# A change to a kernel

A Trainium2 kernel in raw Bass. Each change is traced through the code before it is run; then its result is given, and at the end why.

## The inputs

From the reference program:

~~~python
kernel_name = 'mk_adaln_d1_jaxref_r8_3658cc'
_drawn_inputs = setup_inputs
def setup_inputs(seed: int=0):
    np.random.seed(seed)
    _w = jnp.asarray
    def _L0_attn_setup():
        import jax, jax.numpy as jnp
        import numpy as np
        N_HEAD = 16
        EPS = 1e-06
        def _linear_attention(q, k, v):
            B, H, D = (q.shape[1], q.shape[2], q.shape[3])
            def step(carry, qkv_t):
                S, z = carry
                qt, kt, vt = qkv_t
                S = S + kt[..., :, None] * vt[..., None, :]
                z = z + kt
                num = jnp.einsum('bhi,bhij->bhj', qt, S)
                den = jnp.sum(qt * z, axis=-1, keepdims=True)
                return ((S, z), num / (den + EPS))
            S0 = jnp.zeros((B, H, D, D), q.dtype)
            z0 = jnp.zeros((B, H, D), q.dtype)
            _, y = jax.lax.scan(step, (S0, z0), (q, k, v))
            return y
        key = jax.random.key(seed)
        k1, k2, k3 = jax.random.split(key, 3)
        B, T, C = (2, 256, 128)
        x = jax.random.normal(k1, (B, T, C), dtype=jnp.float32)
        w_attn = jax.random.normal(k2, (C, 3 * C), dtype=jnp.float32) * 0.02
        w_proj = jax.random.normal(k3, (C, C), dtype=jnp.float32) * 0.02
        return {'x': x, 'w_attn': w_attn, 'w_proj': w_proj}
    _L0_attn_in = _L0_attn_setup()
    def _L0_ffn_setup():
        import jax, jax.numpy as jnp
        import numpy as np
        D = 128
        H = 512
        E = 8
        B, N = (2, 256)
        key = jax.random.key(seed)
        ks = jax.random.split(key, 5)
        x = jax.random.normal(ks[0], (B, N, D), dtype=jnp.float32)
        W1 = jax.random.normal(ks[1], (E, D, H), dtype=jnp.float32) / np.sqrt(D)
        W2 = jax.random.normal(ks[2], (E, H, D), dtype=jnp.float32) / np.sqrt(H)
        Wg = jax.random.normal(ks[3], (D, E), dtype=jnp.float32) / np.sqrt(D)
        bg = jax.random.normal(ks[4], (E,), dtype=jnp.float32) * 0.01
        return {'x': x, 'W1': W1, 'W2': W2, 'Wg': Wg, 'bg': bg}
    _L0_ffn_in = _L0_ffn_setup()
    _L0_c = _w((lambda *s: np.random.randn(*s).astype(np.float32) * 0.05)(2, 128))
    _L0_wmod = _w((lambda *s: np.random.randn(*s).astype(np.float32) * 0.05)(128, 6 * 128) * 128 ** (-0.5))
    _d = {'L0_attn_x': _L0_attn_in['x'], 'L0_attn_w_attn': _L0_attn_in['w_attn'], 'L0_attn_w_proj': _L0_attn_in['w_proj'], 'L0_ffn_W1': _L0_ffn_in['W1'], 'L0_ffn_W2': _L0_ffn_in['W2'], 'L0_ffn_Wg': _L0_ffn_in['Wg'], 'L0_ffn_bg': _L0_ffn_in['bg'], 'L0_c': _L0_c, 'L0_wmod': _L0_wmod}
    _x0 = _d['L0_attn_x']
    _d['L0_attn_x'] = jax.random.normal(jax.random.fold_in(jax.random.key(seed), 1), (2, 2048, 128), dtype=_x0.dtype)
    del _x0
    return _d
def setup_inputs(seed=0):
    import zlib
    import numpy as np
    out = dict(_drawn_inputs(seed))
    spreads = {}
    factors = {'L0_attn_w_attn': 8.0, 'L0_attn_w_proj': 8.0, 'L0_ffn_bg': 3.051}
    for name, (base, spread) in spreads.items():
        noise = np.random.default_rng([zlib.crc32(name.encode()), seed]).standard_normal(out[name].shape)
        drawn = base * np.exp(spread * noise) if base else spread * noise
        out[name] = jnp.asarray(drawn.astype(out[name].dtype))
    for name, factor in factors.items():
        out[name] = (out[name] * factor).astype(out[name].dtype)
    return out
~~~

## The kernel

This version passes the check below. Parts that the changes do not touch are left out, as marked.

~~~python
from contextlib import ExitStack
import concourse.bass as bass
from concourse import mybir
F32 = mybir.dt.float32
I32 = mybir.dt.int32
ALU = mybir.AluOpType
ACT = mybir.ActivationFunctionType
AX = mybir.AxisListType
B, T, C = 2, 2048, 128
HEADS, HD = 16, 8
# ... lines 11 to 16 stand in the diff
L = 64
HC = HID // P
SLOT_TILES = NT + E - 1
EXPERT_TILES = NT + 1
REGION = EXPERT_TILES * P
CHUNKS = GT * P // L
QUADS = 4
ROW = 2 * C + 8
# ... lines 25 to 28 left out
EPS = 1e-5
DEN_EPS = 1e-6
MOD_MIN = 0.25
def wait_ge(eng, sem, value):
    if not isinstance(value, int) or value > 0:
        eng.wait_ge(sem, value)
class Count:
    def __init__(self, eng, sem, before=0):
        self.eng, self.sem, self.before, self.n = eng, sem, before, 0
    def link(self, *instructions):
        for ins in instructions:
            if ins is not None:
                self.n += 1
                ins.then_inc(self.sem, 1)
        self.eng.wait_ge(self.sem, self.before + self.n)
def build(nc, x, w_attn, w_proj, w1, w2, wg, bg, c, wmod, out):
    sorted_rows = nc.dram_tensor("sorted_rows", ((E * EXPERT_TILES + 1) * P, ROW), F32, kind="Internal").ap()
    with ExitStack() as ctx:
        def sb(name, shape, dt=F32):
            return ctx.enter_context(nc.sbuf_tensor(name, shape, dt))
        def sem(name):
            return ctx.enter_context(nc.semaphore(name))
        x_all = sb("x_all", [P, NT, C])
        row_buf = [sb(f"row_buf{n}", [P, GT, ROW]) for n in range(2)]
# ... lines 53 to 55 left out
        wproj = sb("wproj", [P, C])
        wproj_b = sb("wproj_b", [P, B, C])
        wg_sb = sb("wg_sb", [P, E])
        bg_row = sb("bg_row", [1, E])
        bg_bc = sb("bg_bc", [P, E])
        wmod_sb = sb("wmod_sb", [P, 6 * C])
        c_col = sb("c_col", [P, B])
        c_exp = sb("c_exp", [P, B])
        c_silu = sb("c_silu", [P, B])
        c_bc = sb("c_bc", [P, B, P])
        sa_col = sb("sa_col", [P, B])
        ca1_col = sb("ca1_col", [P, B])
        mod_bc = sb("mod_bc", [P, B, 4, C])
        gate_a = sb("gate_a", [P, B, 2, C])
        gate_s = sb("gate_s", [P, B, 2, C])
        ident = sb("ident", [P, P])
        ones = sb("ones", [P, P])
        zeros = sb("zeros", [P, ROW])
        upper = sb("upper", [P, P])
        block = sb("block", [P, P])
        block_b = sb("block_b", [P, B, P])
        quad_head = sb("quad_head", [P, QUADS])
# ... lines 78 to 81 left out
        stats = sb("stats", [P, NT, 6])
        mean = sb("mean", [P, NT])
        var = sb("var", [P, NT])
        diff = sb("diff", [P, NT])
        root = sb("root", [P, NT])
        rstd, shift = sb("rstd", [P, NT]), sb("shift", [P, NT])
        minus_half = sb("minus_half", [P, GT])
        stats2 = sb("stats2", [P, GT, 6])
        mean2, diff2, var2, guess2, newton2, rstd2 = (
            sb(n, [P, GT]) for n in ("mean2", "diff2", "var2", "guess2", "newton2", "rstd2"))
# ... lines 92 to 106 left out
        den = sb("den", [P, GT * HEADS])
# ... lines 108 to 112 left out
        h2_t = sb("h2_t", [P, GT * P])
# ... lines 114 to 145 left out
        gb_diff = sb("gb_diff", [P, C])
        bank = [ctx.enter_context(nc.psum_tensor(f"bank{n}", [P, 512], F32)) for n in range(8)]
        F0, F1, F2, S0, S1, ST, Y0, Y1 = bank
        score_bank, y_bank = [S0, S1], [Y0, Y1]
        LOGIT, RANK, TOTAL = (F0[:, i * GT * E:(i + 1) * GT * E] for i in range(3))
        x_in = [sem(f"x_in{g}") for g in range(G)]
# ... lines 152 to 158 stand in the diff
        q_mm, k_mm, v_mm, kt_mm, den_mm = (sem(n) for n in ("q_mm", "k_mm", "v_mm", "kt_mm", "den_mm"))
        eq_ready, ek_ready, q_ready, k_ready, qm_ready = (
            sem(n) for n in ("eq_ready", "ek_ready", "q_ready", "k_ready", "qm_ready"))
        v_ready, kn_ready, kq_ready, qz_ready, inv_ready, inv_mm, rden_ready = (
            sem(n) for n in ("v_ready", "kn_ready", "kq_ready", "qz_ready", "inv_ready", "inv_mm", "rden_ready"))
        score_mm, probs_ready = sem("score_mm"), sem("probs_ready")
        kv_mm, state_ready, y_mm, y_ready = (sem(n) for n in ("kv_mm", "state_ready", "y_mm", "y_ready"))
        proj_mm, x1_ready = sem("proj_mm"), sem("x1_ready")
        var2_ready, guess2_ready, norm2_ready, centred, plain_ready = (
            sem(n) for n in ("var2_ready", "guess2_ready", "norm2_ready", "centred", "plain_ready"))
        h2_ready, h2t_mm, h2t_ready, logit_mm, onehot_ready, rank_mm, slots_ready = (
            sem(n) for n in ("h2_ready", "h2t_mm", "h2t_ready", "logit_mm", "onehot_ready", "rank_mm",
                             "slots_ready"))
        scattered = [sem(f"scattered{n}") for n in range(2)]
        tails_ready, table_ready, closed = sem("tails_ready"), sem("table_ready"), sem("closed")
        row_in = [sem(f"row_in{n}") for n in range(RING)]
        row_mm, col_ready, w1c_ready, w2c_ready, up_mm, gelu_ready, down_mm, gated_ready, yrow_ready = (
            sem(n) for n in ("row_mm", "col_ready", "w1c_ready", "w2c_ready", "up_mm", "gelu_ready", "down_mm",
                             "gated_ready", "yrow_ready"))
        row_out = [sem(f"row_out{n}") for n in range(RING)]
        def close_runs(eng, queue_experts):
            eng.wait_ge(tails_ready, 1)
            for e in queue_experts:
                row = eng.value_load(tail_i[0:1, e:e + 1], min_val=e * REGION, max_val=e * REGION + NT * P)
                eng.dma_start(sorted_rows[bass.ds(row, P)], zeros[:]).then_inc(closed, 16)
# ... lines 184 to 188 left out
        def _(sp):
            with nc.allow_non_contiguous_dma(reason="256 values of c, by column"):
                sp.dma_start(c_col[:], c.rearrange("b c -> c b")).then_inc(c_in, 16)
            sp.dma_start(wmod_sb[:], wmod).then_inc(wmod_in, 16)
            for g in range(G):
                for b in range(B):
                    sp.dma_start(x_all[:, GT * g + 2 * b:GT * g + 2 * b + 2, :], x_v[b, g]).then_inc(x_in[g], 16)
            sp.dma_start(w1_all[:], w1.rearrange("e d h -> d e h")).then_inc(w1_in, 16)
# ... lines 197 to 208 stand in the diff
            for ring in range(RING):
                load(ring, ring)
            with sp.Fori(1, ROUNDS - 1) as k:
                for ring in range(RING):
# ... lines 213 to 215 left out
            for ring in range(RING):
                sp.wait_ge(row_out[ring], 16 * len(range(ring, SLOT_TILES, RING)))
        @blk.gpsimd
        def _(pool):
            chain = Count(pool, pool_chain)
            chain.link(nc.gpsimd.memset(zeros[:], 0.0))
            pool.dma_start(sorted_v[E * EXPERT_TILES], zeros[:]).then_inc(scattered[1], 16)
# ... lines 223 to 232 left out
            nc.gpsimd.affine_select(out=bl, in_=bl, compare_op=ALU.is_ge, fill=0.0, base=HD - 1,
                                    pattern=[[HD, HEADS], [0, HD]], channel_multiplier=-1).then_inc(masks, 1)
            chain.link(nc.gpsimd.memset(causal[:], 1.0))
            for half in range(2):
                rows = slice(L * half, L * half + L)
                nc.gpsimd.affine_select(out=causal[rows], in_=causal[rows], compare_op=ALU.is_ge, fill=0.0, base=0,
                                        pattern=[[0, QUADS], [1, L]], channel_multiplier=-1).then_inc(masks, 1)
                pool.wait_ge(masks, 2 + half)
            for n in range(2):
                nc.gpsimd.memset(v_m[n][:], 0.0).then_inc(masks, 1)
            for n in range(2):
                nc.gpsimd.memset(k_q[n][:], 0.0).then_inc(masks, 1)
            for n in range(2):
                nc.gpsimd.memset(k_n[n][:], 0.0).then_inc(masks, 1)
# ... lines 247 to 254 left out
            nc.gpsimd.iota(iota_tok[:], pattern=[[0, E], [P, NT]], base=0, channel_multiplier=0,
                           allow_small_or_imprecise_dtypes=True).then_inc(masks, 1)
            nc.gpsimd.iota(iota_tile[:], pattern=[[1, ROUNDS * RING], [0, E]], base=0, channel_multiplier=0,
                           allow_small_or_imprecise_dtypes=True).then_inc(masks, 1)
            nc.gpsimd.iota(prefer[:], pattern=[[0, GT], [-1, E]], base=E, channel_multiplier=0,
                           allow_small_or_imprecise_dtypes=True).then_inc(masks, 1)
            nc.gpsimd.iota(counts[:], pattern=[[REGION, E], [0, GT + 1]], base=0, channel_multiplier=0,
                           allow_small_or_imprecise_dtypes=True).then_inc(masks, 1)
            nc.gpsimd.iota(region[:], pattern=[[REGION, E]], base=0, channel_multiplier=0,
                           allow_small_or_imprecise_dtypes=True).then_inc(masks, 1)
# ... lines 265 to 270 stand in the diff
            def route_norm(r, par):
                ready = r + 1 if isinstance(r, int) else pool.to_reg(r + 1)
                x1, h2 = row_buf[par][:, :, C:2 * C], row_buf[par][:, :, 0:C]
                pool.wait_ge(masks, 2)
                pool.wait_ge(norm2_ready, ready)
                nc.gpsimd.tensor_tensor(h2, x1, mean2[:].unsqueeze(2).broadcast_to([P, GT, C]), ALU.subtract
                                        ).then_inc(centred, 1)
                pool.wait_ge(masks, 2)
                pool.wait_ge(centred, ready)
                nc.gpsimd.tensor_tensor(h2, h2, rstd2[:].unsqueeze(2).broadcast_to([P, GT, C]), ALU.mult
                                        ).then_inc(plain_ready, 1)
            def route_scatter(r, par):
                there = r + 1 if isinstance(r, int) else pool.to_reg(r + 1)
                pool.wait_ge(masks, 12)
                pool.wait_ge(slots_ready, there)
                for t in range(GT):
# ... lines 287 to 297 stand in the diff
                pool.wait_ge(yrow_ready, ready)
                pool.indirect_dma_start(out_rows, bass.IndirectOffsetOnAxis(ap=slot_token[ring][:], axis=0),
                                        y_row[ring], None, bounds_check=B * T - 1, oob_is_err=False
                                        ).then_inc(row_out[ring], 16)
            with pool.Fori(0, ROUNDS - 1) as k:
# ... lines 303 to 307 left out
        def _(act):
            act.dma_start(wqkv[:], w_attn).then_inc(wqkv_in, 16)
            act.dma_start(wproj[:], w_proj).then_inc(wproj_in, 16)
            act.dma_start(wg_sb[:], wg).then_inc(wgate_in, 16)
            act.dma_start(bg_row[:], bg.rearrange("(o e) -> o e", o=1)).then_inc(wgate_in, 16)
# ... lines 313 to 323 stand in the diff
                    last = nc.scalar.activation(xhat[:, t:t + 1, :], x_all[:, bass.ds(n, 1), :], ACT.Identity,
                                                bias=shift[:, bass.ds(n, 1)], scale=rstd[:, bass.ds(n, 1)])
                last.then_inc(xhat_ready, 1)
# ... lines 327 to 333 left out
            def front_exp(f, chain):
# ... lines 335 to 338 left out
                act.wait_ge(k_mm, f + 1)
                chain.link(nc.scalar.activation(relu_k[:], F2[:], ACT.Relu, scale=-1.0))
                act.wait_ge(k_ready, f)
# ... lines 342 to 349 stand in the diff
            def front_v(f, par):
                act.wait_ge(v_mm, f + 1)
                nc.scalar.activation(v_n[par][:], F0[:].rearrange("p (n c) -> p n c", n=CHUNKS), ACT.Copy)
                for half in range(2):
                    rows = slice(L * half, L * half + L)
# ... lines 355 to 374 left out
            def front_rden(f, par):
                act.wait_ge(inv_mm, f + 1)
                nc.scalar.activation(rden[par][:], F2[:], ACT.Copy).then_inc(rden_ready, 1)
            def route_turned(r):
                act.wait_ge(h2t_mm, r + 1)
                nc.scalar.activation(h2_t[:], F0[:], ACT.Copy).then_inc(h2t_ready, 1)
            def step(g, par, chain, front=True, norm=True, route=True):
                f, fpar = g + 1, 1 - par
                if front:
                    front_ht(f)
                    front_exp(f, chain)
                    front_v(f, fpar)
                    front_kn(f, fpar)
                if route:
                    route_turned(g - 1)
                if front:
                    masked_q(f, fpar)
# ... lines 392 to 399 stand in the diff
            front_v(0, 0)
            front_norm(1)
            front_kn(0, 0)
            front_rden(0, 0)
            step(0, 0, chain, route=False)
            before = chain.n
            with act.Fori(0, G // 2 - 2) as k:
                step(2 * k + 1, 1, Count(act, act_chain, before + 4 * k))
                step(2 * k + 2, 0, Count(act, act_chain, before + 4 * k + 2))
            chain.n = before + 2 * (G - 4)
            step(G - 3, 1, chain)
            step(G - 2, 0, chain, norm=False)
# ... lines 412 to 417 stand in the diff
                nc.scalar.activation(h_col[par], [F0, F1][par][:, 0:P], ACT.Copy).then_inc(col_ready, 1)
            def hidden(n, par):
                wait_ge(act, down_mm, n - 1)
                act.wait_ge(up_mm, n + 1)
                nc.scalar.activation(gelu[par], [S0, S1][par][:].rearrange("p (k c) -> p k c", k=HC), ACT.Gelu_apprx_tanh).then_inc(gelu_ready, 1)
# ... lines 423 to 432 left out
            with act.Fori(1, ROUNDS - 1) as k:
                experts(k, 0)
            experts(ROUNDS - 1, 1)
        @blk.vector
        def _(dve):
# ... lines 438 to 456 stand in the diff
            chain.link(V.tensor_tensor(c_silu[:], c_col[:], c_exp[:], ALU.mult))
            dve.wait_ge(consts, 2)
# ... lines 459 to 507 stand in the diff
                V.scalar_tensor_tensor(out=q_t[par][:], in0=F1[:], scalar=0.0, in1=exp_q[:], op0=ALU.max,
                                       op1=ALU.add).then_inc(q_ready, 1)
            def front_elu_k(f, par):
                dve.wait_ge(ek_ready, f + 1)
                V.scalar_tensor_tensor(out=k_t[par][:], in0=F2[:], scalar=0.0, in1=exp_k[:], op0=ALU.max,
                                       op1=ALU.add).then_inc(k_ready, 1)
            def first_z_and_rden(chain):
# ... lines 515 to 520 left out
                V.tensor_tensor(qz[:], z_t[0][:], q_t[0][:], ALU.mult).then_inc(qz_ready, 1)
                rden_and_slots(0, 0, 0, chain, True, False)
            def core_probs(g, s, b, quads=range(QUADS)):
                wait_ge(dve, y_mm, 4 * g + 2 * s - 1)
                for q in quads:
                    dve.wait_ge(score_mm, 16 * g + 8 * s + 4 * b + q + 1)
                    V.tensor_tensor(probs[:, s, b, q, :], score_bank[q % 2][:, 0:QUADS * L],
                                    causal[:].rearrange("p a t -> p (a t)"), ALU.mult).then_inc(probs_ready, 1)
            def core_state(g, u):
                dve.wait_ge(kv_mm, 4 * g + u + 1)
# ... lines 531 to 535 left out
            def core_y(g, par, u):
                s, half = u // 2, u % 2
                if u == 0:
                    dve.wait_ge(rden_ready, g + 1)
                dve.wait_ge(y_mm, 4 * g + u + 2)
                r = rden[par][:].rearrange("p (b s h t) -> p b s h t", b=B, s=2, h=2)[:, :, s, half, :]
                V.tensor_tensor(y_n[:, s, :, L * half:L * half + L],
                                y_bank[half][:, 0:2 * L].rearrange("p (b t) -> p b t", b=B), r,
                                ALU.mult).then_inc(y_ready, 1)
            def core_x1(g, par, turn):
                if par:
                    dve.wait_ge(scattered[1], 16 * GT * turn + 16)
                elif not isinstance(g, int) or g:
                    dve.wait_ge(scattered[0], 16 * GT * turn)
# ... lines 550 to 552 left out
                V.tensor_tensor(row_buf[par][:, :, C:2 * C], x_all[:, bass.ds(GT * g, GT), :],
                                F0[:].rearrange("p (t c) -> p t c", t=GT), ALU.add).then_inc(x1_ready, 1)
            def route_stats(r, par, chain):
                dve.wait_ge(x1_ready, r + 2)
                for t in range(GT):
                    last = V.bn_stats(stats2[:, t, :], row_buf[par][:, t, C:2 * C])
# ... lines 559 to 570 stand in the diff
                V.tensor_tensor(h2, h2, mod_bc[:, :, 1, :].unsqueeze(2).broadcast_to([P, B, 2, C]),
                                ALU.add).then_inc(h2_ready, 1)
            def z_and_argmax(f, par, r, chain, front, route):
                def scan(b):
                    return V.tensor_tensor_scan(z_t[par][:, 2 * P * b:2 * P * b + 2 * P],
                                                ones[:, 0:1].broadcast_to([P, 2 * P]),
# ... lines 577 to 579 left out
                if route:
                    dve.wait_ge(logit_mm, r + 1)
# ... lines 582 to 591 left out
                if front:
                    V.tensor_tensor(qz[:], z_t[par][:], q_t[par][:], ALU.mult).then_inc(qz_ready, 1)
# ... lines 594 to 599 left out
            def rden_and_slots(f, r, par, chain, front, route):
# ... lines 601 to 617 left out
                if front:
                    V.tensor_copy(qz[:].rearrange("p (n j) -> p n j", j=HD),
                                  den_inv[:].unsqueeze(2).broadcast_to([P, GT * HEADS, HD])).then_inc(inv_ready, 1)
                if route:
# ... lines 622 to 624 left out
                    chain.link(a)
                    chain.link(V.tensor_reduce(slot_f[:], pick_row[:], AX.X, ALU.add))
                    V.tensor_copy(slot_i[par][:], slot_f[:]).then_inc(slots_ready, 1)
            LINKS = 3 + 3 + 1 + 7 + 7
# ... lines 629 to 635 stand in the diff
                core_y(g, par, 0)
                if route:
                    route_newton(g - 1, chain)
                if front:
                    front_elu_q(f, fpar)
# ... lines 641 to 652 left out
                if front:
                    core_state(g, 4)
                    core_probs(f, 0, 0, FIRST)
                rden_and_slots(f, g - 1, 1 - par, chain, front, route)
                if front:
                    core_probs(f, 0, 0, LAST)
# ... lines 659 to 664 stand in the diff
            front_elu_q(0, 0)
            front_elu_k(0, 0)
            first_z_and_rden(chain)
# ... lines 668 to 675 stand in the diff
                step(2 * k + 2, 0, k + 1, Count(dve, dve_chain, before + 2 * LINKS * k + LINKS))
            chain.n = before + LINKS * (G - 2)
# ... lines 678 to 684 stand in the diff
            chain.link(V.tensor_tensor(cnt[:], place[0:1, :, GT], region[:], ALU.subtract))
            chain.link(V.tensor_tensor(r_cmp[:], cnt[:].unsqueeze(2).broadcast_to([1, E, NT]), iota_tok[:], ALU.is_gt))
            chain.link(V.tensor_reduce(tiles_e[:], r_cmp[:], AX.X, ALU.add))
            chain.link(V.tensor_tensor_scan(tiles_cum[:], ones[0:1, 0:1].broadcast_to([1, E]), tiles_e[:], 0.0,
                                            ALU.mult, ALU.add))
# ... lines 690 to 718 left out
            def finish(n, par, ring, k):
                row = slot_row[ring]
                wait_ge(dve, row_in[ring], 16 * k + 16)
                V.scalar_tensor_tensor(out=gb_sel[par], in0=gb_diff[:], scalar=row[:, 2 * C + 1:2 * C + 2],
                                       in1=mod_bc[:, 0, 3], op0=ALU.mult, op1=ALU.add).then_inc(gated_ready, 1)
# ... lines 724 to 730 left out
                V.tensor_tensor(y_row[ring], y_gated[par], row[:, C:2 * C], ALU.add).then_inc(yrow_ready, 1)
# ... lines 732 to 749 left out
        def _(pe):
            mm = nc.tensor.matmul
            pe.wait_ge(c_ready, 1)
            pe.wait_ge(wmod_in, 16)
            pe.wait_ge(wgate_in, 32)
# ... lines 755 to 770 stand in the diff
                if not isinstance(f, int) or f >= 1:
                    pe.wait_ge(x1_ready, f)
                for t in range(GT):
                    last = nc.tensor.transpose(F0[:, t * P:(t + 1) * P], xhat[:, t, :], ident[:])
                last.then_inc(xt_mm, 1)
            def front_qkv(f):
                pe.wait_ge(ht_ready, f + 1)
                pe.wait_ge(kn_ready, f)
                mm(F1[:], wqkv[:, 0:C], h_t[:], start=True, stop=True).then_inc(q_mm, 1)
                pe.wait_ge(rden_ready, f)
                mm(F2[:], wqkv[:, C:2 * C], h_t[:], start=True, stop=True).then_inc(k_mm, 1)
# ... lines 782 to 806 left out
            def core_scores(g, par, s, b, quads=range(QUADS)):
                t = 2 * b + s
                if s == 0 and b == 0:
                    pe.wait_ge(qm_ready, g + 1)
                    pe.wait_ge(kq_ready, g + 1)
                for q in quads:
                    pe.wait_ge(probs_ready, 16 * g + 8 * s + 4 * b + q + 1)
                    for n in range(2):
                        tok = t * P + n * L
                        for half in range(2):
                            last = mm(score_bank[q % 2][L * half:L * half + L, 2 * L * n:2 * L * n + 2 * L],
                                      k_q[par][:, q, tok:tok + L], q_m[par][:, 2 * half:2 * half + 2, tok:tok + L],
                                      start=True, stop=True)
                    last.then_inc(score_mm, 1)
            def core_across(g, par, u):
                s, half = u // 2, u % 2
                pe.wait_ge(state_ready, 4 * g + u + 1)
                pe.wait_ge(y_ready, 4 * g + u + 1)
                for b in range(B):
                    tok = (2 * b + s) * P + half * L
                    mm(y_bank[half][:, b * L:b * L + L], state[:, half, b, :], q_t[par][:, tok:tok + L],
                       start=(b == 0), stop=False, skip_group_check=True)
                if u == 0:
                    pe.wait_ge(kn_ready, g + 1)
                    pe.wait_ge(v_ready, g + 1)
                for b in range(B):
                    n = 2 * (2 * b + s) + half
                    last = mm(ST[:, b * L:(b + 1) * L], k_n[par][:, n, :], v_n[par][:, n, :], start=False, stop=True, skip_group_check=True)
                last.then_inc(kv_mm, 1)
            def core_within(g, par, u):
                s, half = u // 2, u % 2
                masked = 2 + 16 * g + 8 * s + 8
                masked = masked if isinstance(masked, int) else pe.to_reg(masked)
                pe.wait_ge(masks, 5)
                pe.wait_ge(probs_ready, masked)
# ... lines 842 to 848 left out
                last.then_inc(y_mm, 1)
            def core_proj(g, front, route):
# ... lines 851 to 854 left out
                pe.wait_ge(y_ready, 2 + 4 * g + 4)
# ... lines 856 to 866 left out
            def route_logits(r):
# ... lines 868 to 871 left out
                last.then_inc(logit_mm, 1)
            def route_rank(r):
                pe.wait_ge(onehot_ready, r + 1)
                hot = onehot[:].rearrange("p n e -> p (n e)")
                mm(RANK, upper[:], hot, start=True, stop=True)
# ... lines 877 to 886 stand in the diff
                core_across(g, par, 1)
                core_scores(g, par, 1, 0, FIRST)
                core_scores(g, par, 1, 0, LAST)
                core_within(g, par, 1)
                if front:
# ... lines 892 to 901 left out
                if front:
                    core_scores(f, fpar, 0, 0, FIRST)
                    front_den(f)
                if route:
                    route_rank(g - 1)
                if front:
# ... lines 908 to 923 stand in the diff
                step(2 * k + 2, 0)
            step(G - 1, 1, front=False)
            route_turn(G - 1, 1)
            route_logits(G - 1)
            route_rank(G - 1)
            pe.wait_ge(slots_ready, G)
# ... lines 930 to 986 left out
~~~

## The check

Each version is built for the chip and then run in the instruction-level simulator with its race detector on. The run must end, and the outputs must be finite and agree with the reference within bounds. A version can fail by a data race, a semaphore race, a deadlock, NaN or inf, wrong values, a read of memory that it has not written, or a refusal by the build. The simulator fills memory that was never written with NaN and refuses most reads of bytes that still belong to an earlier tile.

## Change 1, to the kernel above

~~~diff
--- before.py
+++ after.py
@@ -11,6 +11,7 @@
 E, HID = 8, 512
 P = 128
 NT = B * T // P
+HEAD, TAIL = slice(0, 8), slice(8, 32)
 FIRST, LAST = (0, 1), (2, 3)
 GT = 4
 G = NT // GT
@@ -152,7 +153,9 @@
         c_in, wmod_in, wqkv_in, wproj_in, wgate_in, w1_in, w2_in = (
             sem(n) for n in ("c_in", "wmod_in", "wqkv_in", "wproj_in", "wgate_in", "w1_in", "w2_in"))
         consts, masks = sem("consts"), sem("masks")
-        c_exp_done, c_ready, mod_mm, mod_ready = (sem(n) for n in ("c_exp_done", "c_ready", "mod_mm", "mod_ready"))
+        c_exp_done, c_ready, cols_mm, mod_mm, quad_ready, mod_out, gate_chain, gates_ready = (
+            sem(n) for n in ("c_exp_done", "c_ready", "cols_mm", "mod_mm", "quad_ready", "mod_out", "gate_chain",
+                             "gates_ready"))
         var_ready, root_ready, norm_ready = sem("var_ready"), sem("root_ready"), sem("norm_ready")
         dve_chain, act_chain, pool_chain = sem("dve_chain"), sem("act_chain"), sem("pool_chain")
         xhat_ready, xt_mm, ht_ready = sem("xhat_ready"), sem("xt_mm"), sem("ht_ready")
@@ -197,12 +200,13 @@
             sp.dma_start(w2_all[:], w2.rearrange("e (k p) d -> p e k d", p=P)).then_inc(w2_in, 16)
             close_runs(sp, range(0, E, 2))
             sp.wait_ge(table_ready, 1)
-            sp.wait_ge(closed, 16 * E)
-            for n in range(2):
-                sp.wait_ge(scattered[n], 16 * (NT // 2 + n))
             def load(n, ring):
                 tile = sp.value_load(t_row_i[0:1, n:n + 1] if isinstance(n, int) else t_row_i[0:1, bass.ds(n, 1)],
                                      min_val=0, max_val=E * EXPERT_TILES)
+                if isinstance(n, int) and n == 0:
+                    sp.wait_ge(closed, 16 * E)
+                    for half in range(2):
+                        sp.wait_ge(scattered[half], 16 * (NT // 2 + half))
                 wait_ge(sp, yrow_ready, n - RING + 1)
                 sp.dma_start(slot_row[ring], sorted_v[bass.ds(tile, 1)].rearrange("o p c -> p (o c)")
                              ).then_inc(row_in[ring], 16)
@@ -265,6 +269,24 @@
             chain.link(nc.gpsimd.memset(minus_half[:], -0.5))
             chain.link(nc.gpsimd.memset(carry[:], 1.0))
             nc.gpsimd.memset(carry[:, :, 0:1], 0.0).then_inc(masks, 1)
+            gates = Count(pool, gate_chain)
+            pool.wait_ge(var_ready, 2)
+            nc.gpsimd.tensor_tensor(root[:, TAIL], var[:, TAIL], minus_half[:, 0:1].broadcast_to([P, NT - 8]), ALU.pow
+                                    ).then_inc(root_ready, 1)
+            pool.wait_ge(probs_ready, 2)
+            for b in range(B):
+                g_in = mod_bc[:, b, 0:4:3, :]
+                gates.link(nc.gpsimd.tensor_scalar(gate_s[:, b], g_in, 0.0, None, ALU.is_ge))
+                gates.link(nc.gpsimd.tensor_scalar(gate_s[:, b], gate_s[:, b], 2.0, -1.0, ALU.mult, ALU.add))
+                gates.link(nc.gpsimd.tensor_tensor(gate_a[:, b], gate_s[:, b], g_in, ALU.mult))
+                gates.link(nc.gpsimd.tensor_scalar(gate_a[:, b], gate_a[:, b], MOD_MIN, None, ALU.max))
+                gates.link(nc.gpsimd.tensor_tensor(g_in, gate_a[:, b], gate_s[:, b], ALU.mult))
+            pool.wait_ge(wproj_in, 16)
+            for b in range(B):
+                last = nc.gpsimd.tensor_tensor(wproj_b[:, b], wproj[:], mod_bc[:, b, 0], ALU.mult)
+            gates.link(last)
+            nc.gpsimd.tensor_scalar(mod_bc[:, :, 2, :], mod_bc[:, :, 2, :], 1.0, None, ALU.add
+                                    ).then_inc(gates_ready, 1)
             def route_root(r):
                 pool.wait_ge(var2_ready, r + 1)
                 nc.gpsimd.tensor_tensor(guess2[:], var2[:], minus_half[:], ALU.pow).then_inc(guess2_ready, 1)
@@ -287,11 +309,16 @@
                     pool.indirect_dma_start(sorted_rows,
                                             bass.IndirectOffsetOnAxis(ap=slot_i[par][:, t:t + 1], axis=0),
                                             row_buf[par][:, t, :], None).then_inc(scattered[par], 16)
-            with pool.Fori(0, G // 2) as k:
-                for par in range(2):
-                    route_root(2 * k + par)
-                    route_norm(2 * k + par, par)
-                    route_scatter(2 * k + par, par)
+            def route(r, par, norm=True):
+                route_root(r)
+                if norm:
+                    route_norm(r, par)
+                route_scatter(r, par)
+            with pool.Fori(0, G // 2 - 1) as k:
+                route(2 * k, 0)
+                route(2 * k + 1, 1)
+            route(G - 2, 0)
+            route(G - 1, 1, norm=False)
             def rows_out(n, ring):
                 ready = n + 1 if isinstance(n, int) else pool.to_reg(n + 1)
                 pool.wait_ge(scattered[0], 16 * NT // 2)
@@ -313,11 +340,10 @@
             chain = Count(act, act_chain)
             act.wait_ge(c_in, 16)
             nc.scalar.activation(c_exp[:], c_col[:], ACT.Exp, scale=-1.0).then_inc(c_exp_done, 1)
-            act.wait_ge(var_ready, 1)
-            nc.scalar.activation(root[:], var[:], ACT.Sqrt).then_inc(root_ready, 1)
-            act.wait_ge(norm_ready, 1)
             def front_norm(f):
                 if not isinstance(f, int) or f:
+                    if isinstance(f, int) and f == 2:
+                        act.wait_ge(norm_ready, 2)
                     act.wait_ge(xt_mm, f)
                 for t in range(GT):
                     n = GT * f + t
@@ -342,8 +368,6 @@
                 nc.scalar.activation(exp_k[:], relu_k[:], ACT.Exp, scale=-1.0).then_inc(ek_ready, 1)
             def masked_q(f, par):
                 act.wait_ge(q_ready, f + 1)
-                if isinstance(f, int) and f == 0:
-                    act.wait_ge(mod_ready, 1)
                 for a in range(QUADS):
                     last = nc.scalar.activation(q_m[par][:, a, :], q_t[par][:], ACT.Copy, scale=quad_head[:, a:a + 1])
                 last.then_inc(qm_ready, 1)
@@ -392,8 +416,12 @@
                     front_rden(f, fpar)
                 if norm:
                     front_norm(f + 1)
+            act.wait_ge(var_ready, 1)
+            nc.scalar.activation(root[:, HEAD], var[:, HEAD], ACT.Sqrt).then_inc(root_ready, 1)
+            act.wait_ge(norm_ready, 1)
             front_norm(0)
             front_ht(0)
+            act.wait_ge(quad_ready, 1)
             front_exp(0, chain)
             act.wait_ge(masks, 9)
             masked_q(0, 0)
@@ -412,6 +440,8 @@
             step(G - 1, 1, None, front=False, norm=False)
             route_turned(G - 1)
             close_runs(act, range(1, E, 2))
+            act.wait_ge(logit_mm, G)
+            nc.scalar.activation(h2_t[:, 0:1], c_col[:, 0:1], ACT.Gelu_apprx_tanh)
             def column(n, par):
                 wait_ge(act, up_mm, n - 1)
                 act.wait_ge(row_mm, n + 1)
@@ -438,19 +468,30 @@
             V = nc.vector
             chain = Count(dve, dve_chain)
             def spread(st, mean, diff, var, chain):
-                V.tensor_tensor(diff[:], st[:, :, 1], st[:, :, 4], ALU.subtract)
-                V.tensor_tensor(mean[:], st[:, :, 1], st[:, :, 4], ALU.add)
-                chain.link(V.tensor_tensor(var[:], st[:, :, 2], st[:, :, 5], ALU.add))
-                V.tensor_scalar(mean[:], mean[:], 0.5, None, ALU.mult)
-                V.tensor_scalar(var[:], var[:], 1.0 / C, EPS, ALU.mult, ALU.add)
-                chain.link(V.tensor_tensor(diff[:], diff[:], diff[:], ALU.mult))
-                return V.scalar_tensor_tensor(out=var[:], in0=diff[:], scalar=0.25, in1=var[:], op0=ALU.mult,
-                                              op1=ALU.add)
+                V.tensor_tensor(diff, st[:, :, 1], st[:, :, 4], ALU.subtract)
+                V.tensor_tensor(mean, st[:, :, 1], st[:, :, 4], ALU.add)
+                chain.link(V.tensor_tensor(var, st[:, :, 2], st[:, :, 5], ALU.add))
+                V.tensor_scalar(mean, mean, 0.5, None, ALU.mult)
+                V.tensor_scalar(var, var, 1.0 / C, EPS, ALU.mult, ALU.add)
+                chain.link(V.tensor_tensor(diff, diff, diff, ALU.mult))
+                return V.scalar_tensor_tensor(out=var, in0=diff, scalar=0.25, in1=var, op0=ALU.mult, op1=ALU.add)
             def newton(rstd, guess, tmp, var, chain):
-                chain.link(V.tensor_tensor(tmp[:], guess[:], guess[:], ALU.mult))
-                chain.link(V.tensor_tensor(tmp[:], tmp[:], var[:], ALU.mult))
-                chain.link(V.tensor_scalar(tmp[:], tmp[:], -0.5, 1.5, ALU.mult, ALU.add))
-                return V.tensor_tensor(rstd[:], guess[:], tmp[:], ALU.mult)
+                chain.link(V.tensor_tensor(tmp, guess, guess, ALU.mult))
+                chain.link(V.tensor_tensor(tmp, tmp, var, ALU.mult))
+                chain.link(V.tensor_scalar(tmp, tmp, -0.5, 1.5, ALU.mult, ALU.add))
+                return V.tensor_tensor(rstd, guess, tmp, ALU.mult)
+            def first_spread(groups, tiles):
+                for g in groups:
+                    dve.wait_ge(x_in[g], 32)
+                    for t in range(GT):
+                        last = V.bn_stats(stats[:, GT * g + t, :], x_all[:, GT * g + t, :])
+                chain.link(last)
+                spread(stats[:, tiles, :], mean[:, tiles], diff[:, tiles], var[:, tiles], chain
+                       ).then_inc(var_ready, 1)
+            def first_rstd(tiles):
+                chain.link(newton(rstd[:, tiles], root[:, tiles], diff[:, tiles], var[:, tiles], chain))
+                V.scalar_tensor_tensor(out=shift[:, tiles], in0=mean[:, tiles], scalar=-1.0, in1=rstd[:, tiles],
+                                       op0=ALU.mult, op1=ALU.mult).then_inc(norm_ready, 1)
             dve.wait_ge(c_exp_done, 1)
             chain.link(V.tensor_scalar(c_exp[:], c_exp[:], 1.0, None, ALU.add))
             chain.link(V.reciprocal(c_exp[:], c_exp[:]))
@@ -459,49 +500,25 @@
             for b in range(B):
                 last = V.tensor_scalar(c_bc[:, b, :], ones[:], c_silu[:, b:b + 1], None, ALU.mult)
             last.then_inc(c_ready, 1)
-            for g in range(G):
-                dve.wait_ge(x_in[g], 32)
-                for t in range(GT):
-                    last = V.bn_stats(stats[:, GT * g + t, :], x_all[:, GT * g + t, :])
-            chain.link(last)
-            spread(stats, mean, diff, var, chain).then_inc(var_ready, 1)
-            dve.wait_ge(mod_mm, 1)
+            first_spread(range(2), HEAD)
+            dve.wait_ge(cols_mm, 1)
             V.tensor_copy(sa_col[:], F1[:, 0:B])
             V.tensor_scalar(ca1_col[:], F1[:, B:2 * B], 1.0, None, ALU.add)
             V.tensor_copy(bg_bc[:], F2[:, 0:E])
+            dve.wait_ge(root_ready, 1)
+            chain.link(V.reciprocal(root[:, HEAD], root[:, HEAD]))
+            first_rstd(HEAD)
+            dve.wait_ge(masks, 1)
+            V.tensor_copy(block_b[:], block[:].unsqueeze(1).broadcast_to([P, B, P]))
+            V.tensor_reduce(quad_head[:], block[:].rearrange("p (q a j) -> p a q j", q=QUADS, a=QUADS)[:, :, :, 0],
+                            AX.X, ALU.add).then_inc(quad_ready, 1)
+            V.memset(den[:, 0:1], 0.0).then_inc(y_ready, 2)
+            V.memset(den[:, 1:2], 0.0).then_inc(x1_ready, 1)
+            first_spread(range(2, G), TAIL)
+            dve.wait_ge(mod_mm, 1)
             for b in range(B):
                 last = V.tensor_copy(mod_bc[:, b].rearrange("p k c -> p (k c)"), [S0, S1][b][:])
                 last.then_inc(probs_ready, 1)
-            dve.wait_ge(root_ready, 1)
-            chain.link(V.reciprocal(root[:], root[:]))
-            chain.link(newton(rstd, root, diff, var, chain))
-            V.scalar_tensor_tensor(out=shift[:], in0=mean[:], scalar=-1.0, in1=rstd[:], op0=ALU.mult,
-                                   op1=ALU.mult).then_inc(norm_ready, 1)
-            dve.wait_ge(probs_ready, 2)
-            for b in range(B):
-                gb_in = mod_bc[:, b, 0:4:3, :]
-                V.tensor_scalar(gate_s[:, b], gb_in, 0.0, None, ALU.is_ge)
-                last = V.tensor_scalar(gate_a[:, b], gb_in, -1.0, None, ALU.mult)
-            V.tensor_scalar(mod_bc[:, :, 2, :], mod_bc[:, :, 2, :], 1.0, None, ALU.add)
-            chain.link(last)
-            for b in range(B):
-                last = V.tensor_tensor(gate_a[:, b], gate_a[:, b], mod_bc[:, b, 0:4:3, :], ALU.max)
-                V.tensor_scalar(gate_s[:, b], gate_s[:, b], 2.0, -1.0, ALU.mult, ALU.add)
-            chain.link(last)
-            chain.link(V.tensor_scalar(gate_a[:], gate_a[:], MOD_MIN, None, ALU.max))
-            for b in range(B):
-                last = V.tensor_tensor(mod_bc[:, b, 0:4:3, :], gate_a[:, b], gate_s[:, b], ALU.mult)
-            chain.link(last)
-            dve.wait_ge(wproj_in, 16)
-            for b in range(B):
-                V.tensor_tensor(wproj_b[:, b], wproj[:], mod_bc[:, b, 0], ALU.mult)
-            dve.wait_ge(masks, 1)
-            V.tensor_copy(block_b[:], block[:].unsqueeze(1).broadcast_to([P, B, P]))
-            V.tensor_reduce(quad_head[:], block[:].rearrange("p (q a j) -> p a q j", q=QUADS, a=QUADS)[:, :, :, 0],
-                            AX.X, ALU.add).then_inc(mod_ready, 1)
-            V.tensor_tensor(gb_diff[:], mod_bc[:, 1, 3], mod_bc[:, 0, 3], ALU.subtract)
-            V.memset(den[:, 0:1], 0.0).then_inc(y_ready, 2)
-            V.memset(den[:, 1:2], 0.0).then_inc(x1_ready, 1)
             dve.wait_ge(masks, 3)
             def front_elu_q(f, par):
                 dve.wait_ge(eq_ready, f + 1)
@@ -559,12 +576,18 @@
                 if not isinstance(r, int) or r:
                     dve.wait_ge(plain_ready, r)
                 chain.link(last)
-                spread(stats2, mean2, diff2, var2, chain).then_inc(var2_ready, 1)
+                spread(stats2[:], mean2[:], diff2[:], var2[:], chain).then_inc(var2_ready, 1)
             def route_newton(r, chain):
                 dve.wait_ge(guess2_ready, r + 1)
-                newton(rstd2, guess2, newton2, var2, chain).then_inc(norm2_ready, 1)
-            def route_modulate(r, par, chain):
-                dve.wait_ge(plain_ready, r + 1)
+                newton(rstd2[:], guess2[:], newton2[:], var2[:], chain).then_inc(norm2_ready, 1)
+            def route_modulate(r, par, chain, norm=False):
+                if norm:
+                    for t in range(GT):
+                        last = V.tensor_scalar(row_buf[par][:, t, 0:C], row_buf[par][:, t, C:2 * C],
+                                               mean2[:, t:t + 1], rstd2[:, t:t + 1], ALU.subtract, ALU.mult)
+                    chain.link(last)
+                else:
+                    dve.wait_ge(plain_ready, r + 1)
                 h2 = row_buf[par][:, :, 0:C].rearrange("p (b s) c -> p b s c", b=B)
                 chain.link(V.tensor_tensor(h2, h2, mod_bc[:, :, 2, :].unsqueeze(2).broadcast_to([P, B, 2, C]),
                                            ALU.mult))
@@ -629,7 +652,6 @@
             def step(g, par, turn, chain, front=True, route=True):
                 f, fpar = g + 1, 1 - par
                 n = chain.n
-                core_probs(g, 0, 1, FIRST)
                 core_probs(g, 0, 1, LAST)
                 if route:
                     route_stats(g - 1, 1 - par, chain)
@@ -659,6 +681,7 @@
                 core_y(g, par, 3)
                 if front:
                     core_state(f, 1)
+                    core_probs(f, 0, 1, FIRST)
                 core_x1(g, par, turn)
                 if front and route:
                     assert chain.n - n == LINKS, chain.n - n
@@ -668,8 +691,13 @@
             core_state(0, 0)
             core_probs(0, 0, 0)
             core_state(0, 1)
+            core_probs(0, 0, 1, FIRST)
+            dve.wait_ge(root_ready, 2)
+            first_rstd(TAIL)
             step(0, 0, 0, chain, route=False)
             dve.wait_ge(masks, 15)
+            dve.wait_ge(gates_ready, 1)
+            V.tensor_tensor(gb_diff[:], mod_bc[:, 1, 3], mod_bc[:, 0, 3], ALU.subtract)
             before = chain.n
             with dve.Fori(0, G // 2 - 1) as k:
                 step(2 * k + 1, 1, k, Count(dve, dve_chain, before + 2 * LINKS * k))
@@ -678,7 +706,8 @@
             step(G - 1, 1, G // 2 - 1, chain, front=False)
             route_stats(G - 1, 1, chain)
             route_newton(G - 1, chain)
-            route_modulate(G - 1, 1, chain)
+            dve.wait_ge(norm2_ready, G)
+            route_modulate(G - 1, 1, chain, norm=True)
             z_and_argmax(G, 0, G - 1, chain, False, True)
             rden_and_slots(G, G - 1, 1, chain, False, True)
             V.tensor_copy(tail_i[:], place[0:1, :, GT]).then_inc(tails_ready, 1)
@@ -755,16 +784,15 @@
             pe.wait_ge(consts, 2)
             for k in range(2):
                 mm(F1[:, B * k:B * k + B], wmod_sb[:, k * C:(k + 1) * C], c_silu[:], start=True, stop=True)
-            mm(F2[:, 0:E], ones[0:1, :], bg_row[:], start=True, stop=True)
+            mm(F2[:, 0:E], ones[0:1, :], bg_row[:], start=True, stop=True).then_inc(cols_mm, 1)
             for b in range(B):
                 mm([S0, S1][b][:], c_bc[:, b, :], wmod_sb[:, 2 * C:6 * C], start=True, stop=True)
             pe.wait_ge(pool_chain, 1)
-            mm(ST[:, 0:2 * P], zeros[:, 0:P], zeros[:, 0:2 * P], start=True, stop=True).then_inc(kv_mm, 1)
+            mm(ST[:, 0:P], zeros[:, 0:P], zeros[:, 0:P], start=True, stop=True).then_inc(kv_mm, 1)
             mm(ST[:, 0:P], zeros[:, 0:P], zeros[:, 0:P], start=False, stop=True,
                skip_group_check=True).then_inc(y_mm, 1)
-            mm(ST[:, 0:2 * P], zeros[:, 0:P], zeros[:, 0:2 * P], start=False, stop=True,
+            mm(ST[:, 0:P], zeros[:, 0:P], zeros[:, 0:P], start=False, stop=True,
                skip_group_check=True).then_inc(mod_mm, 1)
-            pe.wait_ge(wqkv_in, 16)
             def front_x(f):
                 pe.wait_ge(xhat_ready, f + 1)
                 pe.wait_ge(v_ready, f)
@@ -877,10 +905,9 @@
                 mm(TOTAL, ones[:], hot, start=True, stop=True).then_inc(rank_mm, 1)
             def step(g, par, front=True, route=True):
                 f, fpar = g + 1, 1 - par
-                core_scores(g, par, 0, 1, FIRST)
+                core_scores(g, par, 0, 1, LAST)
                 if front:
                     front_x(f)
-                core_scores(g, par, 0, 1, LAST)
                 core_within(g, par, 0)
                 if front:
                     front_qkv(f)
@@ -908,16 +935,20 @@
                     core_scores(f, fpar, 0, 0, LAST)
                 core_within(g, par, 3)
                 if front:
+                    core_across(f, fpar, 0)
+                    core_scores(f, fpar, 0, 1, FIRST)
                     front_inv(f)
-                    core_across(f, fpar, 0)
                 core_proj(g, front, route)
             front_x(0)
+            pe.wait_ge(wqkv_in, 16)
             front_qkv(0)
             front_kt(0, 0)
             front_den(0)
             front_inv(0)
             core_scores(0, 0, 0, 0)
             core_across(0, 0, 0)
+            core_scores(0, 0, 0, 1, FIRST)
+            pe.wait_ge(gates_ready, 1)
             step(0, 0, route=False)
             with pe.Fori(0, G // 2 - 1) as k:
                 step(2 * k + 1, 1)
~~~

### Trace

**1. The hunks in order.**
- Slices `HEAD` = 0:8 and `TAIL` = 8:32 appear.
- Semaphore `mod_ready` goes; `cols_mm`, `quad_ready`, `mod_out`, `gate_chain`, `gates_ready` come.
- SP: the waits on `closed` and `scattered` move into `load` for n = 0.
- Pool: `root[:, TAIL]` by pow, the gates on `mod_bc`, `wproj_b`; the routing loop is peeled, with `norm=False` for G-1.
- ACT: Sqrt covers HEAD only, `norm_ready` 2 gates f = 2, `quad_ready` is new, and a Gelu write to `h2_t[:, 0:1]` is added.
- DVE: helpers take access patterns, statistics run in two parts, gate work leaves, `core_probs(.., 0, 1, FIRST)` moves one step earlier, and the last group is normalised here.
- PE: `cols_mm`, narrower ST zeroing, `wqkv_in` later, and `core_scores(.., 0, 1, FIRST)` plus `core_across(f, fpar, 0)` earlier.

**2. Can `root_ready` be met by the wrong increment?** ACT adds one after `var_ready` 1; Pool adds one after `var_ready` 2. DVE reaches the second `var_ready` increment only past its own `dve.wait_ge(root_ready, 1)`. The first increment is therefore ACT's, and `root_ready` 2 needs both. HEAD holds a square root and gets `V.reciprocal`; TAIL holds var^-0.5 and gets none. Both then enter `newton` as an inverse root. `minus_half` is linked on Pool before use, and the [P, 1] to [P, 24] broadcast matches 32 - 8.

**3. Statistics regions.** `first_spread(range(2), HEAD)` fills tiles 0..7, and `range(2, G)` fills 8..31. ACT `front_norm(0)` and `(1)` read tiles 0..7 under `norm_ready` 1. Step 0 calls `front_norm(2)` with the integer 2, so it waits for `norm_ready` 2 before tiles 8..11. Later calls follow it on ACT. DVE supplies the second increment before its step 0, and needs only ACT's `masked_q(0, 0)`, `front_v`, `front_kn` and `front_rden`, which all precede ACT's step 0. No cycle appears.

**4. Early columns.** `cols_mm` sits on the F2 matmul, after both F1 matmuls. The Trainium skill's TensorE page says matmuls start and end in program order, so F1 is also complete. PE continues in S0 and S1, other banks. Before PE reuses F1 and F2 in `front_qkv(0)` it waits for `ht_ready`, which ACT gives after `norm_ready` 1, later on DVE than the three reads.

**5. ST zeroing is halved. Does anything lose its zero?** The accumulation writes `ST[:, b * L:(b + 1) * L]` for b = 0, 1, columns 0..127. `ST[:, 0:P]` covers exactly those. `mod_mm` is on the third ST matmul, and DVE waits for it before `core_state(0, 0)`, so none of these three ST writes meets that read. It also follows the S0 and S1 matmuls.

**6. Gates on Pool.** `probs_ready` reaches 2 through the two DVE copies into `mod_bc`. For each b: sign in {0, 1}, then ±1, then sign × g = |g|, then max with 0.25, then × sign. This equals the removed arithmetic, without the separate negation. Each dependent instruction is linked. All operands are SBUF. The two `wproj_b` writes follow the link of `g_in`; the second is linked, and each core's first share precedes its second share. `gates_ready` comes after.
Readers: PE waits `gates_ready` before step 0, hence before `core_proj`. DVE waits before `gb_diff` and before any `route_modulate`. Pool needs `var_ready` 2, `probs_ready` 2 and `wproj_in`, none dependent on PE's step 0, so PE's wait ends.

**7. `block_b` and `quad_head`.** Both are written after `masks` 1. ACT takes `quad_ready` before `front_exp(0)` and so before `masked_q`. DVE reaches `quad_ready` after `root_ready` 1, already issued by ACT. `y_ready` +2 and `x1_ready` +1 keep their values.

**8. Score order.** Prologue: scores b=0 use probabilities indices 0..3, then b=1 q=0,1 are indices 4,5. PE waits for index 4 at `probs_ready` 5 = 2 + three products, so S0's index 2 has been read. DVE consumes in the same order. Step 0 opens with LAST on both engines.
Middle, g=3, f=4: PE issues scores(4,0,0,LAST), within(3,3), across(4,0), scores(4,0,1,FIRST), `front_inv(4)`, proj(3). DVE issues probs(4,0,0,LAST), y(3,3), state(4,1), probs(4,0,1,FIRST), x1(3). State(4,1) wants `kv_mm` 18 = 1 + 16 + 1, given by across(4,0). The probability buffer wait is `y_mm` 15 = 1 + 12 + 2, so units 0 and 1 of g=3, the s=0 readers, have finished.
Last: the loop ends with g=6, which supplies FIRST for 7; step 7 starts at LAST and, having no front, adds no extra.

**9. `core_across(f, fpar, 0)` before `front_inv(f)`.** It waits `y_ready` 4f+1 = 2 + 4g + 3, so Y0's read by `core_y(g, par, 2)` is over; `core_y(g, par, 3)` reads Y1. It waits `state_ready` 4f+1, supplied by `core_state(g, 4)`. `kn_ready` and `v_ready` f+1 come from ACT's `front_v` and `front_kn`, ahead of `front_rden(f)`, which alone needs `inv_mm`. No circle closes.

**10. `front_x(f)` after LAST.** DVE's LAST has no need of `front_x(f)`. `x1_ready` f is supplied by `core_x1(g-1)`, before DVE's step g. F0 ordering is unchanged.

**11. Last routing group.** Pool's loop covers r = 0..5, then 6, then 7 without norm. `plain_ready` totals 7, and `route_stats(7)` waits for 7. `route_root(7)` still gives `guess2_ready` 8. DVE waits for `norm2_ready` 8, then computes (x - mean2) × rstd2 with two fp32 pointer scalars, and links. Is row buffer 1 free? `core_x1(7)` waited `scattered[1]` ≥ 16·4·3 + 16, which covers r=5's scatter. Pool's scatter of 7 waits for `slots_ready` 8, later than `h2` on DVE. The added link lies outside `step`, so `LINKS` is untouched.

**12. ACT's Gelu write.** `h2_t` is last read by `route_logits(7)`; `logit_mm` G covers it. `c_col` was loaded under `c_in`. `close_runs` before it waits for `tails_ready`, which DVE gives without ACT.

**13. SP waits.** The first `load(0, 0)` does its value load after `table_ready`, then waits for `closed` 128 and `scattered` 256 and 272 before reading `sorted_rows`. The later symbolic loads follow on SP.

**14. Removed names.** Both printed uses of `mod_ready` are gone. `mod_out` is unused. Left-out lines cannot be checked for either.

**15. Weighing.** No printed line yields a fault. The riskiest new access is PE's early Y0 write in `core_across(f, fpar, 0)`, closed by `pe.wait_ge(y_ready, 4 * g + u + 1)`; next come the Pool gates, closed by `gates_ready`. The forecast is a pass, with residual doubt over unseen lines and builder rules for Pool operations.

Verdict before the run: it passes the check (chance of passing: 85 in 100).

### Result

The version passed the check.

## Why change 1 passed

A near version failed with a data race:

~~~text
RaceCondition: Single-core race (core 0)
READ(x_all) without proper synchronization with prior op WRITE(x_all) that updates x_in0 to 16, but this READ only waited on x_in0 >= 0. The prior op is SDMA packets on HWDGE queue of SP (qSPDynamicHW) engines 0,1,2,3,4,5,6,7,8,9,10,11,12,13,14,15 (#2 on engine 0).
Prior Instruction I-54 :  SP DMACopy out=[dt.float32@x_all_set:[[4096, 128], [128, 2], [1, 128]]] in=[dt.float32@in_L0_attn_x_dram_set:[[128, 128], [16384, 2], [1, 128]]] queue=qSPDynamicHW mode=Copy oob_is_err=True cce_op=AluOpType.bypass single_packet=False ant_dge_precooked=True  update:S[x_in0]+=16
[cut]
~~~

From that version to this one (the hunks that bear on the fault; 14 others are left out):

~~~diff
--- before.py
+++ after.py
@@ -333,9 +341,8 @@
             act.wait_ge(c_in, 16)
             nc.scalar.activation(c_exp[:], c_col[:], ACT.Exp, scale=-1.0).then_inc(c_exp_done, 1)
-            def roots(part, tiles):
-                act.wait_ge(var_ready, part + 1)
-                nc.scalar.activation(root[:, tiles], var[:, tiles], ACT.Sqrt).then_inc(root_ready, 1)
             def front_norm(f):
                 if not isinstance(f, int) or f:
+                    if isinstance(f, int) and f == 2:
+                        act.wait_ge(norm_ready, 2)
                     act.wait_ge(xt_mm, f)
                 for t in range(GT):
@@ -410,7 +417,9 @@
                 if norm:
                     front_norm(f + 1)
+            act.wait_ge(var_ready, 1)
+            nc.scalar.activation(root[:, HEAD], var[:, HEAD], ACT.Sqrt).then_inc(root_ready, 1)
+            act.wait_ge(norm_ready, 1)
             front_norm(0)
             front_ht(0)
-            roots(1, TAIL)
             act.wait_ge(quad_ready, 1)
             front_exp(0, chain)
@@ -500,5 +506,7 @@
             V.tensor_scalar(ca1_col[:], F1[:, B:2 * B], 1.0, None, ALU.add)
             V.tensor_copy(bg_bc[:], F2[:, 0:E])
-            first_rstd(0, HEAD)
+            dve.wait_ge(root_ready, 1)
+            chain.link(V.reciprocal(root[:, HEAD], root[:, HEAD]))
+            first_rstd(HEAD)
             dve.wait_ge(masks, 1)
             V.tensor_copy(block_b[:], block[:].unsqueeze(1).broadcast_to([P, B, P]))
~~~

ACT reads `x_all` in `front_norm` and has no wait of its own on `x_in`. In this version the reads of groups 0 and 1 are covered by a chain. DVE runs `dve.wait_ge(x_in[g], 32)` in `first_spread(range(2), HEAD)`, then `first_rstd(HEAD)` raises `norm_ready`, and ACT executes `act.wait_ge(norm_ready, 1)` before `front_norm(0)`. Groups from 2 on are covered by the wait for `norm_ready` 2 at f == 2.

The near version defines `roots` but its printed code calls only `roots(1, TAIL)`, after `front_norm(0)`. It has neither a HEAD root nor a `norm_ready` 1 wait before that call. The message names a READ of `x_all` that waited only for `x_in0 >= 0` against the SP load that brings `x_in0` to 16. It does not name the reader; likely it is ACT's `front_norm(0)`, since the DVE statistics wait for 32.

Behind it stood a likely deadlock, not run: DVE's `first_rstd(0, HEAD)`, whose body is not printed, presumably waits for `root_ready` 1, while ACT's only root waits for `var_ready` 2, which DVE raises later. The kernel before the change had `act.wait_ge(norm_ready, 1)` ahead of every `front_norm`.

The rule comes from the message and the DMA page: a read of DMA-written bytes must be ordered after the load's completion, here by the load's full semaphore count, directly or through a chain.

On a chip. No chip run of this version is shown, and a pass in the simulator leaves that open.

The trace in hindsight. The forecast was right. Step 3 decided it by placing `front_norm(0)` and `(1)` under `norm_ready` 1, though it did not follow the chain back to `x_in[g]` 32.

Step 3, "needs only ACT's `masked_q(0, 0)`...", is false: DVE also needs `front_exp(0)` for `eq_ready` and `ek_ready`, and Pool's pow for `root_ready` 2.

Step 12, "which DVE gives without ACT", is false: DVE's last step waits for `rden_ready` 8 from ACT. That ACT work precedes `close_runs`, so no cycle follows.

Steps 4 and 12 rest partly on the left-out bodies of `front_ht` and `route_logits`. The pass settles, for the checker, the doubts about Pool operand rules and unseen uses of `mod_ready` or `mod_out`.

To carry over. When a start-up wait is split into parts or moved, check for each reader of a DMA-filled buffer which wait, direct or chained, still carries the load's full count before its first read; a helper that is defined but never called for one part gives no order.
